# A change to a kernel

A Trainium2 kernel in raw Bass. Each change is traced through the code before it is run; then its result is given, and at the end why.

## The inputs

The reference program's inputs, by name, type and shape:

~~~text
L0_attn_x: float32 [8, 256, 256]
L0_attn_Wq: float32 [256, 2048]
L0_attn_Wk: float32 [256, 512]
L0_attn_Wv: float32 [256, 512]
L0_attn_Wo: float32 [2048, 256]
L0_attn_gq: float32 [128]
L0_attn_gk: float32 [128]
L0_ffn_gate_w: float32 [8, 256]
L0_ffn_w1: float32 [8, 176, 256]
L0_ffn_w2: float32 [8, 256, 176]
L0_ffn_w3: float32 [8, 176, 256]
L0_ffn_sw1: float32 [176, 256]
L0_ffn_sw2: float32 [256, 176]
L0_ffn_sw3: float32 [176, 256]
L0_ffn_expert_bias: float32 [8]
L0_c: float32 [8, 256]
L0_wmod: float32 [256, 1536]
L1_attn_w_q: float32 [128, 256]
L1_attn_w_k: float32 [128, 256]
L1_attn_w_v: float32 [128, 256]
L1_attn_w_o: float32 [256, 128]
L1_attn_gate: float32 [1]
L1_attn_M: float32 [128, 128]
L1_attn_z: float32 [128]
L1_ffn_norm_w: float32 [256]
L1_ffn_gate_w: float32 [16, 256]
L1_ffn_gate_b: float32 [16]
L1_ffn_w1: float32 [16, 512, 256]
L1_ffn_b1: float32 [16, 512]
L1_ffn_w2: float32 [16, 256, 256]
L1_ffn_b2: float32 [16, 256]
L1_c: float32 [8, 256]
L1_wmod: float32 [256, 1536]
~~~

## The kernel

This version passes the check below. Parts that the changes do not touch are left out, as marked.

~~~python
import numpy as np
import concourse.bass as bass
from concourse import mybir
from contextlib import ExitStack
ALU = mybir.AluOpType
ACT = mybir.ActivationFunctionType
AXX = mybir.AxisListType.X
F32 = mybir.dt.float32
BF16 = mybir.dt.bfloat16
U32 = mybir.dt.uint32
I32 = mybir.dt.int32
NB, NT, NU = 8, 16, 128
# ... lines 13 to 18 left out
SIGNAL = {
    stage: name
    for name, stages in {
# ... lines 22 to 32 left out
        "lin_on_pe": "qk_mm vv_mm ls_mm num o1_t wo1", "lin_on_dve": "el_min el_out ls_mask den o1", "lin_on_act": "el_exp vv_out o1_out",
        "res_on_dve": "res",
    }.items()
    for stage in stages.split()
}
ENGINE = {
    stage: (engine, float(weight))
    for engine, stages in {
        "PE": "n_mm .25 n_pre .2 n_sel .95 x_t .25 h_mm 1.8 y_mm .95 g_t .25 g_mm .95 h_t .45 k_mm 1.72 v_mm 1.72 k_t .45 mod_mm 1.72 modc_mm 3.6 f_t .45 f_gate .9 f_rank .4 s_mm 1.2 s_t .22 d_mm .3 d_t .42 d_y 2.15 "
              "p_t .33 scores .67 q_mm 1.73 q_t .45 pv .65 wo .87 qk_mm 1.73 vv_mm .87 ls_mm .65 num .56 o1_t .22 wo1 .87",
# ... lines 43 to 49 left out
    for stage, weight in zip(stages.split()[::2], stages.split()[1::2])
}
HOP, LANDING = 0.2, {"bc": 5.0, "mod_store": 4.0, "clear": 14.0, "w12": 11.0, "xb": 3.2, "w2x": 3.5, "y_add": 4.0, "f_send": 3.0, "store": 4.0}
LANDED = {"x0": 4.5, "cT": 4.0, "wmA": 6.0, "wk": 10.0, "wv": 11.5, "wq": 17.0, "wo": 24.0, "x": 30.0, "wmB": 45.0, "wm1": 50.0, "sw": 55.0, "small1": 55.0, "tables": 20.0, "w0": 60.0}
# ... lines 54 to 56 left out
    def wait_ge(self, sem, value):
        if self.passed.get(sem.name, 0) < value:
            self.passed[sem.name] = value
            self.eng.wait_ge(sem, value)
# ... lines 61 to 66 left out
class Plan:
    def __init__(self):
        self.order, self.count, self.value, self.turn, self.holder, self.at = [], {}, {}, {}, {}, {}
        self.end, self.clock, self.chains = {}, {}, []
        self.free, self.held = list(POOLED), {}
        self.end.update({("in", load): t for load, t in LANDED.items()})
    def add(self, stage, *key, slot=0, by=1, bank=None, first=False, last=False):
        k = (stage, *key)
        sem = SIGNAL.get(stage, stage), slot
        n = self.count[sem] = self.count.get(sem, 0) + by
        self.value[k] = sem, n
        if bank is not None:
            self.at[k] = bank
        if first:
            self.turn[k] = self.holder.get(bank)
        if last:
            self.holder[bank] = k
        self.order.append(k)
    def chain(self, late, steps):
        self.chains.append([late, steps, next(steps), 0.0])
    def begin(self, c):
        late, steps, ask, ready = c
        t = ready
        for k in ask.get("after", ()):
            if k not in self.end:
                return None, None
            t = max(t, self.end[k] + HOP)
        bank = ask.get("bank")
        if ask.get("first"):
            if bank is None:
                if len(self.free) <= ask.get("leave", 1):
                    return None, None
                bank = min(self.free, key=lambda b: self.end.get(self.holder.get(b), 0))
            elif self.held.get(bank):
                return None, None
            t = max(t, self.end.get(self.holder.get(bank), 0) + HOP)
        return max(t, self.clock.get(self.engine(ask), 0)), bank
    def engine(self, ask):
        stage = ask["do"][0]
        if stage in ("f_mul", "f_add") and ask["do"][1:] in ((0, NB - 1),) + tuple((1, b) for b in range(NB)):
            return "DVE"
        return ENGINE[stage][0]
    def run(self, until=None):
        while self.chains and (until is None or until not in self.end):
            best = None
            for c in self.chains:
                t, bank = self.begin(c)
                late = c[2].get("late", c[0])
                if t is not None and (best is None or t + late < best[0]):
                    best = t + late, t, bank, c
            _, t, bank, c = best
            ask = c[2]
            stage, *key = ask["do"]
            weight = ENGINE[stage][1]
            if self.engine(ask) == "DVE" and stage in ("f_mul", "f_add"):
                weight = 0.72
            self.add(stage, *key, slot=ask.get("slot", 0), by=ask.get("by", 1), bank=bank, first=ask.get("first", False), last=ask.get("last", False))
            self.clock[self.engine(ask)] = t + weight
            end = self.end[(stage, *key)] = t + weight + LANDING.get(stage, 0)
            if bank is not None:
                if ask.get("first"):
                    self.held[bank] = True
                    if bank in self.free:
                        self.free.remove(bank)
                if ask.get("last"):
                    self.held[bank] = False
                    if bank in POOLED:
                        self.free.append(bank)
            if not ask.get("aside"):
                c[3] = end + HOP
            try:
# ... lines 138 to 143 stand in the diff
    p = Plan()
    KV, QUERY, FIRSTS, SHARED, DENSE, LINEAR, LATE, UNIT, FILL, TURN = 0.05, 0.1, 0.1, 0.02, 0.1, -0.02, 0.1, 0.1, 0.26, -0.07
    def norm(k, b, *after):
        yield do("ln_var", k, b, after=after)
        yield do("ln_rs", k, b)
    def to_h(l, b, *after):
        yield from norm(2 * l, b, *after)
        yield do("ln_x", 2 * l, b, after=[("h_t", l, b - 1)] * (b > 0) + [("res", 1, b - 1)] * (l == 1 and b > 0))
        bk = yield do("h_t", l, b, first=True, after=([("modc_out", 0)] + [("q_mm", 8 * b - 9)] * (b >= 2) if l == 0 else [("modc_out", 1)] + [("vv_mm", b - 1)] * (b > 0)))
        yield do("h_mod", l, b, bank=bk, last=True)
    def keys(b, t):
        bk = yield do("k_mm", b, t, first=True, after=[("h_mod", 0, b), ("in", "wk")])
        yield do("k_sq", b, t, bank=bk)
        yield do("k_var", b, t)
        yield do("k_rs", b, t)
        yield do("k_n", b, t, bank=bk, last=True, after=[("k_t", b - 1, t)] * (b > 0))
        bk = yield do("k_t", b, t, first=True, after=[("scores", 16 * (b - 1) - 1)] * (b >= 2))
        yield do("k_out", b, t, bank=bk, last=True)
    def values(b, t):
        bk = yield do("v_mm", b, t, first=True, after=[("h_mod", 0, b), ("in", "wv")] + [("pv", 16 * (b - 1) - 1)] * (b >= 2))
        yield do("v_out", b, t, bank=bk, last=True)
    def att_kv(b):
        yield from to_h(0, b)
        for t in range(2):
            yield from keys(b, t)
        for t in range(2):
            yield from values(b, t)
    def start():
        yield do("silu_t", 0, after=[("in", "cT")])
        yield do("silu", 0)
        bk = yield do("modc_mm", 0, first=True, after=[("in", "wmA")])
        yield do("modc_out", 0, bank=bk, last=True)
        yield do("silu_t", 1)
        yield do("silu", 1)
    def start_h():
        yield from to_h(0, 0, ("in", "x0"))
        for t in range(2):
            p.chain(KV, keys(0, t))
            p.chain(KV, values(0, t))
    def fill():
        yield do("zeros")
        yield do("w0_in", by=0, after=[("in", "wo")])
        yield do("ones_v")
        yield do("acc_zero", by=16)
        yield do("gate_t", after=[("in", "small1")])
        yield do("gate")
        yield do("b1_one")
    def no_rows():
        yield do("zrow_0", after=[("modc_mm", 1)])
        yield do("zrow", after=[("in", "tables")])
        yield do("zrow_store", by=16)
        for j in range(REG // 128):
# ... lines 196 to 214 left out
    def queries():
        for n in range(NU // 2):
# ... lines 217 to 224 left out
    def unit(u):
        b, h = u // 16, u % 16
        yield do("scores", u, bank=1 + u % 2, first=True, after=[("q_tout", u // 2), ("k_out", b, 0), ("k_out", b, 1)] + [("scores", u - 1)] * (u > 0))
        if u + 1 < NU:
# ... lines 229 to 236 left out
        yield do("o_out", u, bank=3 + u % 2, last=True, after=[("wo", u - 2)] * (u >= 2))
        yield do("wo", u, bank=5, first=(h == 0), after=[("in", "wo")] + [("wo", u - 1)] * (u > 0))
# ... lines 239 to 276 left out
        before = [("d_act", b, 0, 6 + r)] if i else [("d_act", b - 1, 1, 6 + r)] * (b > 0)
# ... lines 278 to 286 left out
    def lin_attn(b):
# ... lines 288 to 297 left out
        for t in range(2):
            f.append((yield do("num", b, t, first=True, aside=(t == 0))))
        for t in range(2):
            yield do("den", b, t, bank=f[t], after=[("num", b, t)])
        for t in range(2):
            yield do("o1", b, t, bank=f[t], last=True)
        f0 = yield do("o1_t", b, first=True)
        yield do("o1_out", b, bank=f0, last=True)
        f0 = yield do("wo1", b, first=True, after=[("bc", 1, b)])
# ... lines 307 to 342 left out
        if b + 2 < NB:
            yield do("bc", 1, b + 2, slot=4 + b % 2, by=16, aside=True, after=[("f_gb", b)])
        yield do("f_x", b)
        yield do("store", b, by=16)
    def spread(part):
        bk = yield do("n_mm", part, first=True, after=[("s_x", PART - 1, 1)] + [("f_t", 1, NB - 1), ("f_gate", 1, NB - 1)] * part)
        yield do("n_blk", part, bank=bk)
        yield do("n_pre", part, bank=bk)
        yield do("n_tab", part, bank=bk)
        yield do("n_sel", part, bank=bk)
        yield do("n_bi", part, bank=bk, last=True)
    def last_weights():
        yield do("w12", 0, by=48, aside=True, after=[("pv", NU - 17), ("k_mm", NB - 1, 1), ("v_mm", NB - 1, 0), ("v_mm", NB - 1, 1)])
        yield do("w12", 1, by=32, aside=True, after=[("q_mm", NU // 2 - 1)])
        yield do("w12", 2, by=64, aside=True, after=[("wo", NU - 1)])
    def block(n):
        after = [("n_bi", 0), ("store", PART - 1), ("f_send", 1, PART - 1, 1, 3)] + [("y_out", n - RINGS[0]), ("tok", n - RINGS[0])] * (n >= RINGS[0])
        yield do("xb", n, slot=n % RINGS[0], by=16, after=after)
        if n + 1 < FIRST:
            p.chain(FILL, block(n + 1))
        p.chain(FILL, token(n))
        yield do("x_t", n, bank=1, first=True, late=TURN, after=[("x_out", n - 1)] * (n > 0) + [("h_mm", n - 2)] * (n >= 2))
        yield do("x_out", n, bank=1, last=True, late=TURN, after=[("h_mm", n - 2)] * (n >= 2))
        yield do("h_mm", n, bank=2 + n % 2, first=True, after=[("w_in", n)] + [("h_mm", n - 1)] * (n > 0))
        yield do("e_a", n, bank=2 + n % 2, after=[("res", 0, NB - 1)] * (n == 0) + [("e_act", n - 2)] * (n >= 2) + [("e_b", n - 1)] * (n > 0))
        p.chain(FILL, clamp(n))
        yield do("e_tanh", n, after=[("e_g", n - 2)] * (n >= 2))
        yield do("e_g", n)
        yield do("e_act", n, after=[("e_b", n)])
        yield do("y_mm", n, bank=4 + n % 2, first=True, after=[("w2x", n)] + [("y_mm", n - 1)] * (n > 0))
        yield do("y_out", n, bank=4 + n % 2, last=True, after=[("y_add", n - 5)] * (n >= 5))
        yield do("y_add", n, slot=n % 2, by=16, after=[("tok", n)] + [("y_add", n - 2)] * (n >= 2))
    def token(n):
        yield do("tok", n, after=[("xb", n)] + [("y_add", n - 6)] * (n >= 6))
    def clamp(n):
        yield do("e_b", n, bank=2 + n % 2, last=True, after=[("e_a", n)] + [("y_mm", n - 3)] * (n >= 3))
    def weights_in():
        for n in range(FIRST):
            yield do("w_in", n, aside=True, after=[("w12", 2), ("n_bi", 0)] + [("h_mm", n - 2)] * (n >= 2))
    def weights_out():
        for n in range(FIRST):
            yield do("w2x", n, slot=n % 4, by=16, aside=True, after=[("n_bi", 0), ("wo", NU - 1)] + [("y_mm", n - 4)] * (n >= 4))
    def load_block(n):
        p.add("xb", n, slot=RINGS[0] + (n - FIRST) % RINGS[1], by=16)
    p.chain(KV, start_h())
    p.chain(KV, start())
    p.chain(LATE, fill())
    p.chain(FIRSTS, mod_rows(0))
    p.chain(QUERY, queries())
    p.chain(UNIT, unit(0))
    p.chain(LATE, last_weights())
# ... lines 394 to 399 stand in the diff
    for n in range(lo, lo + 2):
        p.add("w2x", n, slot=n % 4, by=16)
    for n in range(lo - 1, hi + 3):
        if n + 1 < hi:
            bk = (0, 1)[(n + 1) % 2]
            p.add("x_t", n + 1, bank=bk, first=True)
            p.add("w_in", n + 1)
            p.add("x_out", n + 1, bank=bk, last=True)
        if lo <= n < hi:
            bk = 2 + n % 3
            p.add("h_mm", n, bank=bk, first=True)
            p.add("e_a", n, bank=bk)
            p.add("e_tanh", n)
            p.add("e_b", n, bank=bk, last=True)
        if lo <= n - 3 < hi:
            p.add("y_out", n - 3, bank=5 + n % 3, last=True)
            p.add("y_add", n - 3, slot=(n - 3) % 2, by=16)
        if lo <= n - 1 < hi:
            p.add("tok", n - 1)
        if lo <= n < hi:
            p.add("e_g", n)
            p.add("e_act", n)
        if lo <= n - 2 < hi:
            p.add("y_mm", n - 2, bank=5 + (n + 1) % 3, first=True)
        if lo <= n and n + 2 < hi:
            p.add("w2x", n + 2, slot=(n + 2) % 4, by=16)
        if lo <= n and n + ahead < hi:
            load_block(n + ahead)
    p.add("merge", by=16 * 4)
    return p
def build(nc, I, out):
    with ExitStack() as ctx:
        def sb(name, shape, dt=F32):
            return ctx.enter_context(nc.sbuf_tensor(name, shape, dt))
        plan = lay_out()
        sems = {k: ctx.enter_context(nc.semaphore(f"{k[0]}_{k[1]}")) for k in plan.count}
# ... lines 436 to 441 stand in the diff
            slot, n = plan.value[(stage, *key)]
            return sems[slot], n
        def mine(stage, *key):
            return sems[plan.value[(stage, *key)][0]]
        bank = [ctx.enter_context(nc.psum_tensor(f"bank{i}", [128, 512], F32)) for i in range(8)]
        modD = [nc.dram_tensor(f"modD{l}", (8, 1536), F32, kind="Internal").ap() for l in range(2)]
        xsD = nc.dram_tensor("xsD", (128 + 16 * REG, ROW), F32, kind="Internal").ap()
        accD = nc.dram_tensor("accD", (2048, 256), F32, kind="Internal").ap()
        RA = sb("RA", [128, 16384])
        RB = sb("RB", [128, 12608])
        X = sb("X", [128, NT, 256])
        BC = sb("BC", [128, 6, 1024])
        SC = sb("SC", [128, 10392])
        RC = RB[:, 5504:12608]
        w13 = RC[:, 0:2816].bitcast(BF16).rearrange("p (c e n) -> p c e n", c=2, e=8)
        w2 = RC[:, 2816:4224].bitcast(BF16).rearrange("p (c n) -> p c n", c=11)
        sw13 = RC[:, 4224:4944].rearrange("p (c n) -> p c n", c=2)
        sw2 = RC[0:88, 5568:6080].rearrange("p (c n) -> p c n", c=2)
        wqkv = RC[:, 6080:6848].rearrange("p (c n) -> p c n", c=2)
        wo1 = RC[:, 6848:7104]
        def ra(a, n):
            return RA[:, a:a + n]
        def sc(a, n):
            return SC[:, a:a + n]
        def pair(a):
            return a.rearrange("p (t n) -> p t n", t=2)
        Wq = ra(0, 4096).rearrange("p (c n) -> p c n", c=2)
        Wk = ra(4096, 1024).rearrange("p (c n) -> p c n", c=2)
        Wv = ra(5120, 1024).rearrange("p (c n) -> p c n", c=2)
        Wo = ra(6144, 4096).rearrange("p (h n) -> p h n", h=16)
        kT = ra(10240, 2048).rearrange("p (r g n) -> p r g n", r=2, g=4)
        Vt = ra(12288, 2048).rearrange("p (r t n) -> p r t n", r=2, t=2)
        hT = ra(14336, 1024).rearrange("p (r c n) -> p r c n", r=2, c=2)
        qT = ra(15360, 1024).rearrange("p (r h n) -> p r h n", r=2, h=2)
        W1 = RA[:, :].rearrange("p (e c n) -> p e c n", e=16, c=2)
        P = RB[:, 0:1536].rearrange("p (r n) -> p r n", r=4)
        PT = RB[:, 1536:2304].rearrange("p (r n) -> p r n", r=2)
        OT = RB[:, 2304:2816].rearrange("p (r n) -> p r n", r=2)
        sq = RB[:, 2816:3328]
        qrow = RC[:, 4944:5456]
        kn = RB[:, 3328:4352].rearrange("p (r n) -> p r n", r=2)
        junk = RB[:, 4352:4480]
        xnA = pair(RB[:, 4480:4992])
        resA = pair(RB[:, 4992:5504])
        WS = RB[:, 0:2048].rearrange("p (r c n) -> p r c n", r=2, c=2)
        W2 = RB[:, 2048:4096].rearrange("p (r c n) -> p r c n", r=4, c=2)
        XT, AA = (RB[:, 4096 + 512 * i:4608 + 512 * i].rearrange("p (r n) -> p r n", r=2) for i in range(2))
        free = BC[:, 2:4, :].rearrange("p b n -> p (b n)")
        zt = BC[:, 3, 0:ROW]
        AC = free[:, 0:512].rearrange("p (r n) -> p r n", r=2)
        AB = free[:, 512:1280].rearrange("p (r n) -> p r n", r=3)
# ... lines 493 to 515 left out
        cb16 = sb("cb16", [128, 128 * 6], BF16)
        identb, ustrict, ones_b = (cb16[:, 128 * i:128 * i + 128] for i in range(3))
        causal = cb16[:, 384:768]
# ... lines 519 to 579 left out
        def psum(stage, *key):
            return bank[plan.at[(stage, *key)]]
# ... lines 582 to 602 left out
        block = ctx.enter_context(nc.Block())
        @block.sync
        def _(sp):
# ... lines 606 to 612 left out
            sp.dma_start(Wo, I["L0_attn_Wo"].rearrange("(h p) n -> p h n", p=128)).then_inc(L["wo"], 16)
# ... lines 614 to 620 left out
            sp.dma_start(wo1, I["wo1"]).then_inc(L["small1"], 16)
# ... lines 622 to 654 left out
            def clear(j):
                on.wait_ge(*done("zrow"))
                to_rows = xsD[128:128 + 16 * REG, :].rearrange("(e a p) n -> a p e n", e=16, p=128)
                sp.dma_start(to_rows[j], zt.unsqueeze(1).broadcast_to([128, 16, ROW])).then_inc(mine("clear", j), 16)
            def xb(n):
# ... lines 660 to 670 left out
                else:
# ... lines 672 to 676 left out
                    on.wait_ge(*done("wo1", NB - 1))
# ... lines 678 to 682 left out
            def w2x(n):
                on.wait_ge(*done("n_bi", n >= FIRST))
                on.wait_ge(*done("wo", NU - 1))
# ... lines 686 to 689 left out
            def w12(i):
                if i == 0:
                    on.wait_ge(*done("pv", NU - 17))
# ... lines 693 to 696 left out
                elif i == 1:
                    on.wait_ge(*done("q_mm", NU // 2 - 1))
                    parts = ((0, 4), (14, 15))
                else:
                    on.wait_ge(*done("wo", NU - 1))
# ... lines 702 to 706 left out
                sp.dma_start(out_v[:, b, :, :], X[:, 2 * b:2 * b + 2, :]).then_inc(mine("store", b), 16)
            run = {"mod_store": mod_store, "bc": bc, "acc_zero": acc_zero, "zrow_store": zrow_store,
                   "clear": clear, "xb": xb, "w12": w12, "w2x": w2x, "store": store}
            for stage, *key in plan.order:
                if stage in run:
                    run[stage](*key)
            on.wait_ge(*done("store", NB - 1))
            on.wait_ge(*done("merge"))
        @block.tensor
        def _(pe):
            on = Once(pe)
            def clear(*stage):
                held = plan.turn[stage]
                if held is not None:
                    on.wait_ge(*done(*held))
            def h_t(l, b):
                ps, x = psum("h_t", l, b), (xnA, xnL)[l]
                on.wait_ge(*done("ln_x", 2 * l, b))
                on.wait_ge(L["ident"], 16)
                clear("h_t", l, b)
                for t in range(2):
                    for c in range(2):
                        m = pe.transpose(ps[:, c * 256 + t * 128:c * 256 + t * 128 + 128], x[:, t, c * 128:c * 128 + 128], ident[:, :])
                m.then_inc(mine("h_t", l, b), 1)
            def k_mm(b, t):
                ps = psum("k_mm", b, t)
                on.wait_ge(*done("h_mod", 0, b))
                on.wait_ge(L["wk"], 16)
                clear("k_mm", b, t)
                for c in range(2):
                    m = pe.matmul(ps[:, :], hT[:, b % 2, c, t * 128:t * 128 + 128], Wk[:, c, :], start=(c == 0), stop=(c == 1))
                m.then_inc(mine("k_mm", b, t), 1)
            def v_mm(b, t):
                ps = psum("v_mm", b, t)
                on.wait_ge(*done("h_mod", 0, b))
                on.wait_ge(L["wv"], 16)
                clear("v_mm", b, t)
                for c in range(2):
                    m = pe.matmul(ps[:, :], hT[:, b % 2, c, t * 128:t * 128 + 128], Wv[:, c, :], start=(c == 0), stop=(c == 1))
                m.then_inc(mine("v_mm", b, t), 1)
            def k_t(b, t):
                ps = psum("k_t", b, t)
                on.wait_ge(*done("k_n", b, t))
                clear("k_t", b, t)
                for g in range(4):
                    m = pe.transpose(ps[:, g * 128:g * 128 + 128], kn[:, t, g * 128:g * 128 + 128], ident[:, :])
                m.then_inc(mine("k_t", b, t), 1)
            def mod_mm(l, n):
                on.wait_ge(*done("silu", l))
                on.wait_ge(L["wm1" if l else "wmB"], 16)
                clear("mod_mm", l, n)
# ... lines 758 to 763 stand in the diff
                clear("modc_mm", l)
                for j in range(4):
                    for c in range(2):
                        m = pe.matmul(psum("modc_mm", l)[:, 8 * j:8 * j + 8], wmod[l][:, c, 128 * j:128 * j + 128], sT[:, l, c, :], start=(c == 0), stop=(c == 1))
                m.then_inc(mine("modc_mm", l), 1)
            def f_t(l, b):
                v = route(l)
                on.wait_ge(*done("f_add" if l == 0 else "f_src", *((l, b) if l == 0 else (b,))))
                clear("f_t", l, b)
                for i in range(2):
                    for c in range(2):
                        m = pe.transpose(psum("f_t", l, b)[:, i * 256 + c * 128:i * 256 + c * 128 + 128], v["src"][:, i, c * 128:c * 128 + 128], ident[:, :])
                m.then_inc(mine("f_t", l, b), 1)
            def f_gate(l, b):
                v = route(1)
                on.wait_ge(*done("f_ht", 1, b))
                on.wait_ge(L["small1"], 128)
                clear("f_gate", 1, b)
                for i in range(2):
                    for c in range(2):
                        m = pe.matmul(psum("f_gate", 1, b)[:, i * 16:i * 16 + 16], v["hhT"][:, i, c, :], gw1[:, c, :], start=(c == 0), stop=(c == 1))
                m.then_inc(mine("f_gate", 1, b), 1)
            def f_rank(l, b):
                ps = psum("f_rank", l, b)
                on.wait_ge(*done("f_hot", l, b))
                on.wait_ge(macc_set, 1)
                if b:
                    on.wait_ge(*done("f_macc", l, b - 1))
                on.wait_ge(L["cb16"], 32)
                clear("f_rank", l, b)
                for i in range(2):
                    pe.matmul(ps[:, 16 * i:16 * i + 16], ones_b, Macc[:, b, :], start=True, stop=False)
                    if i == 1:
                        pe.matmul(ps[:, 16:32], ones_b, Mj[:, 0, :], start=False, stop=False)
                    m = pe.matmul(ps[:, 16 * i:16 * i + 16], ustrict, Mj[:, i, :], start=False, stop=True)
                m.then_inc(mine("f_rank", l, b), 1)
            def s_mm(b, i):
                v = route(0)
                on.wait_ge(*done("f_ht", 0, b))
                on.wait_ge(L["sw"], 32)
                clear("s_mm", b, i)
                for c in range(2):
                    m = pe.matmul(psum("s_mm", b, i)[:, 0:360], v["hhT"][:, i, c, :], sw13[:, c, :], start=(c == 0), stop=(c == 1))
                m.then_inc(mine("s_mm", b, i), 1)
            def s_t(b, i):
                on.wait_ge(*done("s_act", b, i))
                clear("s_t", b, i)
                for c in range(2):
                    m = pe.transpose(psum("s_t", b, i)[0:88, c * 128:c * 128 + 128], sact[:, i, c * 88:c * 88 + 88], ident[:, :])
                m.then_inc(mine("s_t", b, i), 1)
            def d_mm(b, i, e):
# ... lines 815 to 821 left out
            def d_t(b, i, h):
# ... lines 823 to 825 left out
                on.wait_ge(L["cb16"], 32)
                clear("d_t", b, i, h)
                for k, c in enumerate(PIECES[h]):
                    m = pe.transpose(ps[:, 128 * k:128 * k + 128], dact[:, 128 * c:128 * c + 128], identb)
# ... lines 830 to 841 left out
            def p_t(u):
                on.wait_ge(*done("p_norm", u))
                clear("p_t", u)
                for n in range(3):
                    m = pe.transpose(psum("p_t", u)[:, n * 128:n * 128 + 128], P[:, u % 4, n * 128:n * 128 + 128], ident[:, :])
# ... lines 847 to 881 left out
            def wo(u):
                h = u % 16
                on.wait_ge(*done("o_out", u))
                on.wait_ge(L["wo"], 16)
                if h == 0:
                    clear("wo", u)
                for t in range(2):
                    m = pe.matmul(bank[5][:, t * 256:t * 256 + 256], OT[:, u % 2, t * 128:t * 128 + 128], Wo[:, h, :], start=(h == 0 and t == 0), stop=(h == 15), skip_group_check=True)
                m.then_inc(mine("wo", u), 1)
            def n_mm(part):
# ... lines 892 to 894 left out
                pe.matmul(ps[0:16, 0:1], Mt, ones_b[:, 0:1], start=True, stop=True)
                pe.matmul(ps[0:1, 16:32], ones_b[:, 0:1], Mt, start=True, stop=True).then_inc(mine("n_mm", part), 1)
# ... lines 897 to 937 left out
                on.wait_ge(L["bias"], 32)
                clear("g_mm", b)
                for t in range(2):
                    m = pe.matmul(psum("g_mm", b)[:, 256 * t:256 * t + 256], gT[:, 128 * t:128 * t + 128], b2[:, :], start=True, stop=True)
                m.then_inc(mine("g_mm", b), 1)
            def qk_mm(b):
                ps = psum("qk_mm", b)
                on.wait_ge(*done("h_mod", 1, b))
                on.wait_ge(L["small1"], 128)
                clear("qk_mm", b)
                for i in range(2):
                    for c in range(2):
                        m = pe.matmul(ps[:, i * 256:i * 256 + 256], wqkv[:, c, i * 128:i * 128 + 128], h1[:, c, :], start=(c == 0), stop=(c == 1))
                m.then_inc(mine("qk_mm", b), 1)
            def vv_mm(b):
                ps = psum("vv_mm", b)
                clear("vv_mm", b)
                for t in range(2):
                    for c in range(2):
                        m = pe.matmul(ps[:, t * 128:t * 128 + 128], h1[:, c, t * 128:t * 128 + 128], wqkv[:, c, 256:384], start=(c == 0), stop=(c == 1))
                m.then_inc(mine("vv_mm", b), 1)
            def ls_mm(b):
                ps = psum("ls_mm", b)
                on.wait_ge(*done("el_out", b))
                clear("ls_mm", b)
                pe.matmul(ps[:, 0:256], s1T[:, 1, 0:128], s1T[:, 0, 0:256], start=True, stop=True)
                pe.matmul(ps[:, 256:384], s1T[:, 1, 128:256], s1T[:, 0, 128:256], start=True, stop=True).then_inc(mine("ls_mm", b), 1)
            def num(b, t):
                ps = psum("num", b, t)
                on.wait_ge(*done("ls_mask", b))
                on.wait_ge(*done("vv_out", b))
                clear("num", b, t)
                pe.matmul(ps[:, 256:385], s1T[:, 0, t * 128:t * 128 + 128], Mz[:, :], start=True, stop=True)
                if t == 0:
                    m = pe.matmul(ps[:, 0:129], A1[:, 0:128], V1[:, 0, :], start=True, stop=True)
                else:
                    pe.matmul(ps[:, 0:129], A1[:, 128:256], V1[:, 0, :], start=True, stop=False)
                    m = pe.matmul(ps[:, 0:129], A1[:, 256:384], V1[:, 1, :], start=False, stop=True)
                m.then_inc(mine("num", b, t), 1)
            def o1_t(b):
                on.wait_ge(*done("o1", b, 1))
                clear("o1_t", b)
                for t in range(2):
                    m = pe.transpose(psum("o1_t", b)[:, t * 128:t * 128 + 128], o1b[:, t, :], ident[:, :])
                m.then_inc(mine("o1_t", b), 1)
            def wo1_mm(b):
                on.wait_ge(*done("o1_out", b))
                clear("wo1", b)
                for t in range(2):
                    m = pe.matmul(psum("wo1", b)[:, t * 256:t * 256 + 256], O1T[:, t * 128:t * 128 + 128], wo1[:, :], start=True, stop=True)
                m.then_inc(mine("wo1", b), 1)
# ... lines 989 to 995 stand in the diff
        @block.scalar
        def _(act):
            on = Once(act)
            act.dma_start(X[:, 0:2, :], x_v[:, 0:2, :]).then_inc(L["x0"], 16)
            act.dma_start(ident[:, :], I["ident"]).then_inc(L["ident"], 16)
            def silu_t(l):
                on.wait_ge(L["cT"], 16)
                act.activation(th[:, l, :, :], cT[:, l, :, :], ACT.Tanh, scale=0.5).then_inc(mine("silu_t", l), 1)
                if l == 0:
                    tables()
            def tables():
                for k, n in enumerate(("L0_attn_gq", "L0_attn_gk")):
                    act.dma_start(gqk[:, k:k + 1], I[n].rearrange("(p a) -> p a", a=1)).then_inc(L["gqk"], 16)
                for dst, name in ((iotaE[:, :], "iotaE"), (baseE[:, :], "base"), (ecol[:, :], "ecol"),
                                  (iotaB[:, :], "iotaB"), (tokid[:, :], "tokid"), (rowB[0:1, :], "rowB")):
                    act.dma_start(dst, I[name]).then_inc(L["tables"], 16)
                act.dma_start(ebias[:, :], I["L0_ffn_expert_bias"].rearrange("(a n) -> a n", a=1).broadcast_to([128, 8])).then_inc(L["tables"], 16)
            def h_mod(l, b):
                ps, dst = psum("h_mod", l, b), hT[:, b % 2, :, :] if l == 0 else h1
                on.wait_ge(*done("h_t", l, b))
                on.wait_ge(*done("modc_out", l))
                if l == 0 and b >= 2:
                    on.wait_ge(*done("q_mm", 8 * b - 9))
                if l == 1 and b:
                    on.wait_ge(*done("vv_mm", b - 1))
                for c in range(2):
                    m = act.activation(dst[:, c, :], ps[:, c * 256:c * 256 + 256], ACT.Identity, bias=modT[:, l, c, b:b + 1], scale=modT[:, l, 2 + c, b:b + 1])
                m.then_inc(mine("h_mod", l, b), 1)
            def k_sq(b, t):
                ps = psum("k_sq", b, t)
                on.wait_ge(*done("k_mm", b, t))
                if (b, t) != (0, 0):
                    on.wait_ge(*done("k_sq", b - 1 + t, 1 - t))
                for g in range(4):
                    on.wait_ge(junk_own.sem, junk_own.n)
                    m = act.activation(junk[:, 0:128], ps[:, g * 128:g * 128 + 128], ACT.Square, accum_out=ss[:, t, g:g + 1])
                    if g < 3:
                        m.then_inc(junk_own.sem, junk_own.up())
                m.then_inc(mine("k_sq", b, t), 1)
            def v_out(b, t):
                on.wait_ge(*done("v_mm", b, t))
                if b >= 2:
                    on.wait_ge(*done("pv", 16 * (b - 1) - 1))
                act.activation(Vt[:, b % 2, t, :], psum("v_out", b, t)[:, :], ACT.Copy).then_inc(mine("v_out", b, t), 1)
            def s_exp(u):
                s = sm[:, u % 4, :]
                on.wait_ge(*done("s_max", u))
                act.activation(P[:, u % 4, 0:128], P[:, u % 4, 0:128], ACT.Exp, bias=s[:, 2:3], scale=-1.0, accum_out=s[:, 4:5])
                act.activation(P[:, u % 4, 128:384], P[:, u % 4, 128:384], ACT.Exp, bias=s[:, 3:4], scale=-1.0, accum_out=s[:, 5:6]).then_inc(mine("s_exp", u), 1)
            def p_tout(u):
                on.wait_ge(*done("p_t", u))
# ... lines 1047 to 1054 left out
            def p_norm(u):
# ... lines 1056 to 1058 left out
                act.activation(P[:, u % 4, 0:128], P[:, u % 4, 0:128], ACT.Copy, scale=s[:, 6:7])
                act.activation(P[:, u % 4, 128:384], P[:, u % 4, 128:384], ACT.Copy, scale=s[:, 7:8]).then_inc(mine("p_norm", u), 1)
            def o_out(u):
                on.wait_ge(*done("pv", u))
                if u >= 2:
                    on.wait_ge(*done("wo", u - 2))
# ... lines 1065 to 1135 left out
                    on.wait_ge(*done("s_x", b - 1, i))
                act.activation(sact[:, i, 0:176], psum("s_tanh", b, i)[:, 0:176], ACT.Tanh, scale=0.5).then_inc(mine("s_tanh", b, i), 1)
            def s_at(b, i):
                on.wait_ge(*done("s_t", b, i))
                act.activation(actT[:, i, :, :], psum("s_at", b, i)[0:88, 0:256].rearrange("p (c n) -> p c n", c=2), ACT.Copy, scale=0.5).then_inc(mine("s_at", b, i), 1)
            def w_in(n):
                on.wait_ge(*done("n_bi", n >= FIRST))
                on.wait_ge(*done("w12", 2))
                on.wait_ge(L["small1"], 128)
                if n >= 2:
                    on.wait_ge(*done("h_mm", n - 2))
                r = act.value_load(table(0, n), min_val=0, max_val=15)
                for c in range(2):
                    m = act.activation(WS[:, n % 2, c, :], W1[:, bass.ds(r, 1), c, :].rearrange("p a n -> p (a n)"), ACT.Copy, scale=nw[:, c:c + 1])
                m.then_inc(mine("w_in", n), 1)
            def x_out(n):
                on.wait_ge(*done("x_t", n))
                if n >= 2:
                    on.wait_ge(*done("h_mm", n - 2))
                act.activation(XT[:, n % 2, :], psum("x_out", n)[:, 0:256], ACT.Copy).then_inc(mine("x_out", n), 1)
            def e_tanh(n):
                on.wait_ge(*done("e_a", n))
                if n >= 2:
                    on.wait_ge(*done("e_g", n - 2))
                act.activation(AC[:, n % 2, :], AA[:, n % 2, :], ACT.Tanh, scale=0.851).then_inc(mine("e_tanh", n), 1)
            def g_out(b):
                on.wait_ge(*done("g_t", b))
                if b:
                    on.wait_ge(*done("g_mm", b - 1))
                act.activation(gT[:, :], psum("g_out", b)[0:16, 0:256], ACT.Copy).then_inc(mine("g_out", b), 1)
            def el_exp(b):
                on.wait_ge(*done("el_min", b))
                act.activation(e1, e1, ACT.Exp).then_inc(mine("el_exp", b), 1)
            def vv_out(b):
                on.wait_ge(*done("vv_mm", b))
                on.wait_ge(*done("ones_v"))
                if b:
                    on.wait_ge(*done("num", b - 1, 1))
                act.activation(V1[:, :, 0:128], pair(psum("vv_out", b)[:, 0:256]), ACT.Copy).then_inc(mine("vv_out", b), 1)
            def o1_out(b):
                on.wait_ge(*done("o1_t", b))
                if b:
                    on.wait_ge(*done("wo1", b - 1))
                act.activation(O1T, psum("o1_out", b)[:, 0:256], ACT.Copy).then_inc(mine("o1_out", b), 1)
            junk_own = Chain(own["act"])
            run = {"silu_t": silu_t, "h_mod": h_mod, "k_sq": k_sq, "v_out": v_out, "s_exp": s_exp, "p_tout": p_tout, "p_norm": p_norm, "q_tout": q_tout, "o_out": o_out, "gate_t": gate_t, "f_sq": f_sq,
                   "f_src": f_src, "f_gb": f_gb, "f_ht": f_ht, "f_hb": f_hb, "d_tanh": d_tanh, "d_at": d_at, "f_sig": f_sig, "f_exp": f_exp, "s_tanh": s_tanh, "s_at": s_at, "w_in": w_in, "x_out": x_out, "g_out": g_out,
                   "e_tanh": e_tanh, "el_exp": el_exp, "vv_out": vv_out, "o1_out": o1_out}
            for stage, *key in plan.order:
                if stage in run:
                    run[stage](*key)
# ... lines 1187 to 1192 stand in the diff
            def silu(l):
                on.wait_ge(*done("silu_t", l))
                dve.tensor_scalar(th[:, l, :, :], th[:, l, :, :], 0.5, 0.5, ALU.mult, ALU.add).then_inc(ch.sem, ch.up())
                on.wait_ge(ch.sem, ch.n)
                dve.tensor_tensor(sT[:, l, :, :], th[:, l, :, :], cT[:, l, :, :], ALU.mult).then_inc(mine("silu", l), 1)
            def modc_out(l):
                on.wait_ge(*done("modc_mm", l))
                dve.tensor_copy(modT[:, l, 0:2, :], pair(psum("modc_out", l)[:, 0:16])).then_inc(ch.sem, ch.up())
                dve.tensor_scalar(modT[:, l, 2:4, :], pair(psum("modc_out", l)[:, 16:32]), 1.0, None, ALU.add).then_inc(mine("modc_out", l), 1)
            def mod_out(l, n):
                on.wait_ge(*done("mod_mm", l, n))
                if l == 1:
                    on.wait_ge(*done("mod_store", 0))
                dve.tensor_copy(mrow[:, 512 * n:512 * n + 512], psum("mod_out", l, n)[0:8, :]).then_inc(mine("mod_out", l, n), 1)
            def mod_clamp(l, i):
                r, u = mrow[:, (512, 1280)[i]:(768, 1536)[i]], mtmp[:, 256 * i:256 * i + 256]
                on.wait_ge(*done("mod_out", l, 2))
                dve.tensor_scalar(u, r, 0.0, None, ALU.is_ge).then_inc(ch.sem, ch.up())
                on.wait_ge(ch.sem, ch.n)
                dve.tensor_scalar(u, u, 2.0, -1.0, ALU.mult, ALU.add).then_inc(ch.sem, ch.up())
                on.wait_ge(ch.sem, ch.n)
                dve.tensor_tensor(r, r, u, ALU.mult).then_inc(ch.sem, ch.up())
                on.wait_ge(ch.sem, ch.n)
                dve.scalar_tensor_tensor(r, r, 0.25, u, ALU.max, ALU.mult).then_inc(mine("mod_clamp", l, i), 1)
            def mod_one(l):
                on.wait_ge(*done("mod_clamp", l, 1))
                dve.tensor_scalar(mrow[:, 1024:1280], mrow[:, 1024:1280], 1.0, None, ALU.add).then_inc(mine("mod_one", l), 1)
            def ln_var(k, b):
                j = 2 * b
                if k == 0:
                    on.wait_ge(x_of[b], 16)
                elif k == 1:
                    on.wait_ge(*done("res", 0, b))
                elif k == 2:
                    on.wait_ge(*done("s_x", b, 1))
                else:
                    on.wait_ge(*done("res", 1, b))
                for t in range(2):
                    dve.bn_stats(st6[:, j + t, :], X[:, j + t, :]).then_inc(ch.sem, ch.up())
                on.wait_ge(ch.sem, ch.n)
                for t in range(2):
                    dve.bn_aggr(mv[:, j + t, :], st6[:, j + t, :]).then_inc(ch.sem, ch.up())
                on.wait_ge(ch.sem, ch.n)
                dve.tensor_scalar(rs[:, j:j + 2, 0:1], mv[:, j:j + 2, 1:2], 1e-5, None, ALU.add).then_inc(mine("ln_var", k, b), 1)
            def ln_x(k, b):
                j = 2 * b
                on.wait_ge(*done("ln_rs", k, b))
                if k == 0:
                    dst = xnA
                    if b:
                        on.wait_ge(*done("h_t", 0, b - 1))
# ... lines 1244 to 1342 left out
            def f_w(l, b):
# ... lines 1344 to 1346 left out
                at = ch.n
                on.wait_ge(*done("f_src", b))
                dve.tensor_copy(v["src"][:, :, 256].bitcast(U32), tokid[:, 2 * b:2 * b + 2]).then_inc(ch.sem, ch.up())
                on.wait_ge(ch.sem, at)
# ... lines 1351 to 1427 left out
            def s_max(u):
# ... lines 1429 to 1432 left out
                on.wait_ge(L["cb16"], 32)
                if u >= 4:
                    on.wait_ge(*done("p_t", u - 4))
                dve.tensor_tensor_reduce(P[:, u % 4, 0:128], ps[:, 0:128], causal[:, 0:128], rq[:, 0:1], 1e38, ALU.add, ALU.min, s[:, 2:3]).then_inc(ch.sem, ch.up())
                dve.tensor_tensor_reduce(P[:, u % 4, 128:384], ps[:, 128:384], causal[:, 128:384], rq[:, 1:2], 1e38, ALU.add, ALU.min, s[:, 3:4]).then_inc(mine("s_max", u), 1)
# ... lines 1438 to 1441 left out
            def res(l, b):
                ps, tmp, g = psum("res", l, b), (resA, xnL)[l], BC[:, (b % 3, 4 + b % 2)[l], 0:256]
                on.wait_ge(*(done("wo", 16 * b + 15) if l == 0 else done("wo1", b)))
# ... lines 1445 to 1538 left out
            def el_min(b):
                on.wait_ge(*done("qk_mm", b))
                if b:
                    on.wait_ge(*done("wo1", b - 1))
                dve.tensor_scalar(e1, psum("el_min", b)[:, :], 0.0, None, ALU.min).then_inc(mine("el_min", b), 1)
            def el_out(b):
                on.wait_ge(*done("el_exp", b))
                if b:
                    on.wait_ge(*done("num", b - 1, 1))
                dve.scalar_tensor_tensor(s1T.rearrange("p a n -> p (a n)"), psum("el_out", b)[:, :], 0.0, e1, ALU.max, ALU.add).then_inc(mine("el_out", b), 1)
            def ls_mask(b):
                on.wait_ge(*done("ls_mm", b))
                on.wait_ge(L["cb16"], 32)
                dve.tensor_tensor(A1, psum("ls_mask", b)[:, 0:384], mask1[:, :], ALU.mult).then_inc(mine("ls_mask", b), 1)
            def den(b, t):
                ps = psum("den", b, t)
                on.wait_ge(*done("num", b, t))
# ... lines 1556 to 1578 left out
            for stage, *key in plan.order:
                if stage in run:
                    run[stage](*key)
        @block.gpsimd
        def _(pool):
            on = Once(pool)
            pool.dma_start(cb16[:, :], I["cb16"]).then_inc(L["cb16"], 16)
            pool.dma_start(mask1[:, :], I["mask1"]).then_inc(L["cb16"], 16)
# ... lines 1587 to 1631 left out
            def w0_in():
                on.wait_ge(L["wo"], 16)
# ... lines 1634 to 1660 left out
            for stage, *key in plan.order:
                if stage in run:
                    run[stage](*key)
def consts():
# ... lines 1665 to 1667 left out
    c["cb16"] = np.concatenate([np.eye(128), k[None, :] > k[:, None], np.ones((128, 128)), tri, 0 * tri, tri], 1).astype(np.float32)
# ... lines 1669 to 1678 left out
def kernel(**inputs):
# ... lines 1680 to 1693 left out
    f["wo1"] = a["L1_attn_w_o"].T
# ... lines 1695 to 1709 left out
~~~

## The check

Each version is built for the chip and then run in the instruction-level simulator with its race detector on. The run must end, and the outputs must be finite and agree with the reference within bounds. A version can fail by a data race, a semaphore race, a deadlock, NaN or inf, wrong values, a read of memory that it has not written, or a refusal by the build. The simulator fills memory that was never written with NaN and refuses most reads of bytes that still belong to an earlier tile.

## Change 1, to the kernel above

~~~diff
--- before.py
+++ after.py
@@ -138,6 +138,18 @@
                 c[2] = c[1].send(bank)
             except StopIteration:
                 self.chains.remove(c)
+    def keep_busy(self, since):
+        order, at = [], None
+        for k in self.order:
+            if k in self.end and self.engine({"do": k}) == "PE":
+                begin = self.end[k] - ENGINE[k[0]][1]
+                if at is not None and self.end[since] <= at and k in self.turn:
+                    n = min(12, int((begin - at - 0.3) / 0.16))
+                    if n > 0:
+                        order.append(("idle", n, *k))
+                at = self.end[k]
+            order.append(k)
+        self.order = order
 def do(stage, *key, **how):
     return {"do": (stage, *key), **how}
 def lay_out():
@@ -394,6 +406,7 @@
     for steps in (weights_in(), weights_out(), block(0)):
         p.chain(FILL, steps)
     p.run()
+    p.keep_busy(("wo", NU - 1))
     lo, hi, ahead = FIRST, NBLK, 8
     for n in range(lo, lo + ahead):
         load_block(n)
@@ -436,6 +449,7 @@
         LOADS = ("x0", "x1", "x2", "x3", "x4", "cT", "wmA", "wmB", "wm1", "ident", "wk", "wv", "wq", "wo", "gqk", "tables", "cb16", "sw", "small1", "bias", "w0")
         L = {k: ctx.enter_context(nc.semaphore(f"in_{k}")) for k in LOADS}
         consts_set = ctx.enter_context(nc.semaphore("consts_set"))
+        awake = ctx.enter_context(nc.semaphore("awake"))
         macc_set = ctx.enter_context(nc.semaphore("macc_set"))
         own = {e: ctx.enter_context(nc.semaphore(f"{e}_own")) for e in ("dve", "act")}
         def done(stage, *key):
@@ -758,6 +772,15 @@
                 for c in range(2):
                     m = pe.matmul(psum("mod_mm", l, n)[0:8, :], sT[:, l, c, :], wmod[l][:, c, 512 * n:512 * n + 512], start=(c == 0), stop=(c == 1))
                 m.then_inc(mine("mod_mm", l, n), 1)
+            def idle(n, *stage):
+                on.wait_ge(L["cb16"], 32)
+                clear(*stage)
+                for _ in range(n):
+                    pe.matmul(psum(*stage)[:, 0:128], identb, ones_b, start=True, stop=True)
+            ones_w = P[:, 0, :].bitcast(BF16)
+            on.wait_ge(awake, 1)
+            for _ in range(9):
+                pe.matmul(bank[1][:, :], ones_w[:, 0:128], ones_w[:, 128:640], start=True, stop=True)
             def modc_mm(l):
                 on.wait_ge(*done("silu", l))
                 on.wait_ge(L["wm1" if l else "wmA"], 16)
@@ -989,7 +1012,7 @@
             run = {"h_t": h_t, "k_mm": k_mm, "v_mm": v_mm, "k_t": k_t, "mod_mm": mod_mm, "modc_mm": modc_mm, "f_t": f_t, "f_gate": f_gate, "f_rank": f_rank,
                    "s_mm": s_mm, "s_t": s_t, "d_mm": d_mm, "d_t": d_t, "d_y": d_y, "p_t": p_t, "scores": scores, "q_mm": q_mm, "q_t": q_t, "pv": pv, "wo": wo, "n_mm": n_mm,
                    "n_pre": n_pre, "n_sel": n_sel, "x_t": x_t, "h_mm": h_mm, "y_mm": y_mm, "g_t": g_t, "g_mm": g_mm, "qk_mm": qk_mm, "vv_mm": vv_mm, "ls_mm": ls_mm,
-                   "num": num, "o1_t": o1_t, "wo1": wo1_mm}
+                   "num": num, "idle": idle, "o1_t": o1_t, "wo1": wo1_mm}
             for stage, *key in plan.order:
                 if stage in run:
                     run[stage](*key)
@@ -1187,6 +1210,7 @@
         @block.vector
         def _(dve):
             on, ch, ex = Once(dve), Chain(own["dve"]), {}
+            dve.memset(P[:, 0, :], 1.0).then_inc(awake, 1)
             dve.memset(onesf[:, :], 1.0).then_inc(consts_set, 1)
             dve.memset(half[:, :], -0.5).then_inc(consts_set, 1)
             dve.memset(Macc[:, 0, :], 0.0).then_inc(macc_set, 1)
~~~

### Trace

1. Diff inventory.
 - `Plan.keep_busy(since)` rebuilds `self.order`, inserting `("idle", n, *k)` before some PE stages.
 - `lay_out` calls it with `("wo", NU - 1)` after `p.run()`, before the hand-ordered tail.
 - Semaphore `awake` is new.
 - `idle` on PE waits `cb16`, clears the bank and issues n bf16 matmuls into `psum(*stage)[:, 0:128]`.
 - A warm-up on PE waits `awake >= 1` and issues nine matmuls from `P[:, 0, :]` into `bank[1]`.
 - `run` gains `"idle"`.
 - DVE gains a first instruction: the memset of `P[:, 0, :]` with the `awake` increment.

2. `keep_busy` arithmetic. Every key from `run()` has an `end`; tail stages are added later and get no idle. For PE, `end = t + weight + LANDING.get(stage, 0)`, and no PE stage is in `LANDING`, so `begin = end - weight` is t. A gap of 0.4 gives int(0.1/0.16)=0 and nothing; a gap of 1.0 gives int(4.375)=4; a gap of 3 gives 16, capped to 12. The first PE stage has `at` None and is skipped. For stages up to `("wo", 127)`, `self.end[since] <= at` is false; the first PE stage after it may qualify. For non-PE keys `self.engine({"do": k})` reads only `do`, which is supplied. Old entries stay in order, so `value` and `turn` remain valid. Later `p.add` appends to the new list.

3. Dispatch. `("idle", 4, "h_mm", 0)` becomes `idle(4, "h_mm", 0)`, and its `*stage` is `("h_mm", 0)`. `clear(*stage)` looks up `plan.turn[("h_mm", 0)]`, present because `k in self.turn` was required. `psum(*stage)` needs `plan.at`, set because `first` stages get a bank. The printed ACT, DVE, Pool and SP loops dispatch through `if stage in run`; SP's printed dictionary has no idle, and ACT's neither. The DVE and Pool dictionaries are left out, but nothing in the diff adds idle there.

4. Does idle overwrite PSUM that someone still needs? Its bank is that of k, and it sits directly before k on PE. The clear waits for `holder[bank]` as recorded when k took the bank, the same release k requires. Trip `h_mm(2)`: bank 2, previous holder `e_b(0)`, DVE's last read, placed after `e_a(0)`. Trip `num(b, 1)`: `num(b, 0)` was issued just before with its own bank, still held, so the planner gave t=1 a different one; an idle between them leaves `num(b, 0)` intact. Trip `y_mm(1)`: bank 5, and the holder is its previous last reader. A `None` holder means no earlier planned use. Question: could a stage's own waits, now after idle, have protected another reader of the bank? The printed chains `qk_mm` (`el_min` then `el_out`, both DVE) and `num` (`den` then `o1`, both DVE) end in the final reader. In the chains left out, such as `d_mm`, the readers are unseen; the planner's `first`/`last` protocol is all that can be checked there.

5. Do idle's accumulation bits spoil k? Idle uses `start=True, stop=True`, sets bits in columns 0..127 and closes its group. The printed followers overwrite: `qk_mm`, `vv_mm`, `ls_mm`, `num`, `g_mm`, `wo1` begin each region with `start=True`, and `f_rank` does so for each i before accumulating. Per the Trainium skill's PSUM page, such a first matmul clears the bits of the bank in the quadrants written and overwrites. Transposes overwrite as well. `wo` relies on one start per bank, at `h == 0 and t == 0`, but no `wo` follows `("wo", 127)`. The lines of `d_y`, `h_mm` and `y_mm` are left out; a bank-taking first matmul with a start flag is unaffected. Two PE writes from one row tile, as here, run in program order, so idle cannot land after k's result.

6. Could idle deadlock? Its waits are `cb16 >= 32`, from two Pool DMAs issued at the head of that queue, and k's own clear. PE would meet that clear in the next stage anyway; nothing else on PE lies between them. The holder is earlier in the plan, so its producers cannot need k. `Once` records the passed value, and k then skips a wait already satisfied on the same engine. No cycle arises.

7. Idle operands. `identb` and `ones_b` are [128,128] bf16 slices of `cb16`; the output is [128,128] fp32 in PSUM. Both were written by the DMA idle waits for, and `f_rank` and `d_t` already use them. The operand dtypes agree.

8. Warm-up operands. `P[:, 0, :]` is RB columns 0..383, fp32; bitcast gives 768 bf16. The slices 0:128 and 128:640 fit. fp32 1.0 is 0x3F800000, so the bf16 values alternate 0 and 1: finite, and initialised by the memset over all 384 words. The output is [128,512] fp32, exactly one 2 KiB bank. The stationary operand is 128 columns, the moving one 512: legal.

9. Ordering of the warm-up. The memset increments `awake` to 1; PE waits for 1; that is its only increment and only wait, so no semaphore race. DVE issues the memset first, so no hang.

10. Who overwrites `P[:, 0, :]` while PE reads it? The first planned writer is `s_max(0)` on DVE, writing `P[:, 0, 0:128]` and `[128:384]`. It reads the PSUM of `scores(0)`, whose plan key has to be complete first, although the exact wait line is left out. PE issues `scores(0)` after all nine warm-up matmuls, and the Trainium skill's tensor-engine page states that matmuls complete in program order, so that increment covers the reads. The memset itself is ordered before through `awake`. `WS` aliases the same columns, but only the late blocks write it. Whether an early scratch buffer in lines 493 to 515 shares RB 0..383 cannot be seen; the printed aliases `P`, `WS` and RC from 5504 show none.

11. `bank[1]` contents. The first later user is a PE stage in any case (`scores(0)` uses `1 + 0 % 2`, and pooled takers begin on PE), so write follows write on one engine. Any reader waits on that stage's increment. The start flags and transposes of the stages that take the bank discard the warm-up sums. If bank 1 is pooled early, the same argument holds.

12. Other neighbours. The extra DVE memset precedes memsets of other tensors and needs no order with them. One more semaphore is added; the total cannot be formed, since `plan.count` depends on lines left out. No SBUF is allocated.

13. Forecast. The riskiest access is the idle write into a bank before k's data waits; `clear(*stage)` closes it through k's own holder. The second is the P alias, closed by `awake` and by PE completion order before `scores(0)`. The residue is unseen chains in left-out lines and the semaphore count. A pass is expected.

Verdict before the run: it passes the check (chance of passing: 87 in 100).

### Result

The version passed the check. It also gave the right result on a Trainium2 chip.

## Why change 1 passed

A near version failed with a data race:

~~~text
PsumBankConflict: PSUM bank conflict (core 0): Activation READ(bank1) and the earlier PE WRITE(bank1) both use PSUM bank 1, partitions 0-31, and nothing orders them: the earlier instruction is PE instruction #2794 and engine Activation is only synchronized with PE instructions through #2790.
Prior Instruction I-6440 :  PE Matmult out=[dt.float32@bank1_set+384:[[512, 128], [1, 128]]] in=[dt.bfloat16@cb16_set+256:[[768, 128], [1, 128]], dt.bfloat16@cb16_set:[[768, 128], [1, 128]]] start_tensor_calc=True stop_tensor_calc=True tile_size=(128, 128) tile_position=(0, 0) 
[cut]
~~~

From that version to this one:

~~~diff
--- before.py
+++ after.py
@@ -144,8 +144,8 @@
             if k in self.end and self.engine({"do": k}) == "PE":
                 begin = self.end[k] - ENGINE[k[0]][1]
-                if at is not None and self.end[since] <= at:
+                if at is not None and self.end[since] <= at and k in self.turn:
                     n = min(12, int((begin - at - 0.3) / 0.16))
                     if n > 0:
-                        order.append(("idle", n))
+                        order.append(("idle", n, *k))
                 at = self.end[k]
             order.append(k)
@@ -773,8 +773,9 @@
                     m = pe.matmul(psum("mod_mm", l, n)[0:8, :], sT[:, l, c, :], wmod[l][:, c, 512 * n:512 * n + 512], start=(c == 0), stop=(c == 1))
                 m.then_inc(mine("mod_mm", l, n), 1)
-            def idle(n):
+            def idle(n, *stage):
                 on.wait_ge(L["cb16"], 32)
+                clear(*stage)
                 for _ in range(n):
-                    pe.matmul(bank[1][:, 384:512], identb, ones_b, start=True, stop=True)
+                    pe.matmul(psum(*stage)[:, 0:128], identb, ones_b, start=True, stop=True)
             ones_w = P[:, 0, :].bitcast(BF16)
             on.wait_ge(awake, 1)
~~~

The place most easily broken is the PSUM bank that the filler matmuls write, because `idle` runs before the waits of the stage it precedes. Two lines keep it right. `k in self.turn` admits an idle only before a stage that takes a fresh bank, and `clear(*stage)` waits for that bank's recorded last user before `psum(*stage)[:, 0:128]` is written. The stage's own write follows on PE and its readers wait for that, so the fillers are complete when the bank is read.

The near version wrote `bank[1][:, 384:512]` before any PE stage with a gap, without a clear. Its message shows this: PE #2794 writes bank 1 at +384 with operands from `cb16_set`, while Activation reads bank 1 and is synchronized with PE only through #2790. The reader is likely a copy such as `x_out`; the message does not name its stage.

The rule comes from the message, and the Trainium skill's PSUM page agrees: two engines on one bank and quadrant collide even at disjoint columns, and guarding is by bank and quadrant, not by address.

The start-up matmuls into `bank[1]` are safe for a similar reason: they precede every planned PE stage. Their operand is written first under `awake`.

The trace in hindsight. Step 4, with step 6, decided the case: the idle takes the bank of the stage it precedes and waits for that bank's holder. Step 5 rightly kept the later sums apart by their start flags. Step 4 on `d_mm` and similar chains, step 5 on `d_y`, `h_mm` and `y_mm`, step 10 on the `s_max` wait and early aliases of `P`, and step 12 on the semaphore total rested on left-out lines. The simulator pass settles these for the built program under the checker. The separate chip run gave the right result.

To carry over. When filler matmuls are added between planned PE stages, check which bank they write and whether every reader on another engine is ordered against them by bank and quadrant. Unused columns of a bank that another engine may be reading are not a safe target.
